# A change to a kernel

A Trainium2 kernel in raw Bass. Each change is traced through the code before it is run; then its result is given, and at the end why.

## The inputs

From the reference program:

~~~python
kernel_name = 'mk_vit_tower_cls_d2_tok_img1024_r4_789cba'
~~~

The reference program's inputs, by name, type and shape:

~~~text
x: float32 [128, 3, 84, 84]
cls_tok: float32 [1, 1, 256]
L0_tok_pixel_masks: float32 [4, 1, 168, 168]
L0_tok_conv_w: float32 [256, 3, 14, 14]
L0_tok_class_emb: float32 [256]
L0_tok_la_ln_q_g: float32 [256]
L0_tok_la_ln_q_b: float32 [256]
L0_tok_la_wq: float32 [256, 256]
L0_tok_la_ln_kv_g: float32 [256]
L0_tok_la_ln_kv_b: float32 [256]
L0_tok_la_wkv: float32 [256, 512]
L0_tok_la_proj_w: float32 [256, 256]
L0_tok_la_proj_b: float32 [256]
L0_tok_ga_ln_q_g: float32 [256]
L0_tok_ga_ln_q_b: float32 [256]
L0_tok_ga_wq: float32 [256, 256]
L0_tok_ga_ln_kv_g: float32 [256]
L0_tok_ga_ln_kv_b: float32 [256]
L0_tok_ga_wkv: float32 [256, 512]
L0_tok_ga_proj_w: float32 [256, 256]
L0_tok_ga_proj_b: float32 [256]
L0_tok_mod_w: float32 [256, 256]
L0_tok_mod_b: float32 [256]
L0_attn_W_qkv: float32 [256, 768]
L0_attn_b_qkv: float32 [768]
L0_attn_W_out: float32 [256, 256]
L0_attn_b_out: float32 [256]
L0_ffn_ternary_weight: int32 [256, 256]
L0_ffn_bias: float32 [256]
L0_ffn_act_scale: float32 []
L1_attn_Wq: float32 [256, 256]
L1_attn_Wk: float32 [256, 256]
L1_attn_Wv: float32 [256, 256]
L1_attn_Wg: float32 [256, 256]
L1_attn_Wgk1: float32 [256, 16]
L1_attn_Wgk2: float32 [16, 256]
L1_attn_bgk2: float32 [256]
L1_attn_gamma: float32 [256]
L1_attn_beta: float32 [256]
L1_attn_Wout: float32 [256, 256]
L1_ffn_wr: float32 [256]
L1_ffn_br: float32 []
L1_ffn_W1: float32 [8, 256, 1024]
L1_ffn_b1: float32 [8, 1024]
L1_ffn_W2: float32 [8, 1024, 256]
L1_ffn_b2: float32 [8, 256]
~~~

## The kernel

This version passes the check below. Parts that the changes do not touch are left out, as marked.

~~~python
from contextlib import ExitStack
import numpy as np
import concourse.bass as bass
from concourse import mybir
F32 = mybir.dt.float32
I32 = mybir.dt.int32
BF16 = mybir.dt.bfloat16
U32 = mybir.dt.uint32
ALU = mybir.AluOpType
ACT = mybir.ActivationFunctionType
AX = mybir.AxisListType.X
P = 128
C = 256
KC = C // P
IMG, PS = 84, 14
CIN = 3
GRID = IMG // PS
CS = 3
NPW = CS * CS
NW = (GRID // CS) ** 2
NPATCH = NPW * NW
# ... lines 22 to 25 left out
H8, D8 = 8, C // 8
H16, D16 = 16, C // 16
S = NW + 2
RANK = 16
E = 8
F = 1024
FC = F // P
NT = (P * S - E) // P + E
PAY = 2 * C + 1
# ... lines 35 to 42 left out
ROUND = 12582912.0
XBUF = 3
# ... lines 45 to 51 stand in the diff
C_TILE = C_EXP + S * E
C_ROW = C_TILE + NT * E
C_WIDTH = C_ROW + S
C_IOTA = C_WIDTH
# ... lines 56 to 69 stand in the diff
    [81, 82, 87, 91, 112, 113, 116, 130, 144, 191, 198, 209, 209, 215, 215, 222, 225],
    [241, 243, 246, 250, 250, 263, 267, 277, 298, 310, 312, 314, 314, 323, 332, 335, 339],
    [349, 350, 355, 364, 367, 374, 375, 385, 399, 411, 414, 418, 424, 425, 433, 445, 453],
    [454, 465, 465, 482, 505, 536, 573, 573, 605, 671, 866, 954, 1005, 1072, 1170, 1191, 1228],
# ... lines 74 to 95 stand in the diff
    for engine in ("pe", "a", "v", "g"):
        n = 0
        for kind in ["", *(kind for kind, _ in P_STEPS)]:
# ... lines 99 to 102 left out
READY = count_setup()
# ... lines 104 to 111 left out
    for at, _, kind, i in sorted(steps, key=lambda st: st[0:2]):
# ... lines 113 to 129 left out
def build(nc, ap, out):
# ... lines 131 to 133 left out
    with ExitStack() as ctx:
        def sb(name, shape, dt=F32):
            return ctx.enter_context(nc.sbuf_tensor(name, shape, dt))
        def sem(name):
            return ctx.enter_context(nc.semaphore(name))
        bank = {n: ctx.enter_context(nc.psum_tensor(n, [P, 512], F32))
                for n in ("pXm", "pXl", "pConv", "pHT", "pKV", "pT", "pM0", "pM1")}
        pXm, pXl, pConv, pHT, pKV, pT, pM0, pM1 = bank.values()
        cst = sb("cst", [P, C_WIDTH])
# ... lines 143 to 149 stand in the diff
        ga_proj = sb("ga_proj", [P, KC, C])
        mod_w = sb("mod_w", [P, KC, C])
        w_qkv = sb("w_qkv", [P, KC, 3 * C])
        w_out = sb("w_out", [P, KC, C])
# ... lines 154 to 156 left out
        w_gk1 = sb("w_gk1", [P, KC, RANK])
        w_gk2 = sb("w_gk2", [RANK, C])
        w_out1 = sb("w_out1", [P, KC, C])
        vecT = sb("vecT", [P, NVEC + E * FC])
        bc_names = [("proj_b", "L0_tok_la_proj_b", C), ("gproj_b", "L0_tok_ga_proj_b", C), ("mod_b", "L0_tok_mod_b", C),
# ... lines 162 to 165 left out
        bc = {n: sb("bc_" + n, [P, w]) for n, _, w in bc_names}
# ... lines 167 to 172 left out
        pe_sb = sb("pe_sb", [P, RING, C])
        vec_rows = pe_sb[0:NVEC + E * FC, RING - 1, 0:P]
        bnp = sb("bnp", [P, RING, 6])
        mvp = sb("mvp", [P, RING, 2])
        rsp = sb("rsp", [P, RING])
        mhalf = sb("mhalf", [P, 2])
        xhT = sb("xhT", [P, KC, P])
        kv = sb("kv", [P, KVRING, 2 * C])
        cw_raw = kv[:, 0:3, :].rearrange("p a b -> p (a b)")[:, 0:KC * NPIX].rearrange("p (a b) -> p a b", a=KC)
        tw_raw = kv[:, 4, :].rearrange("p (a b) -> p a b", a=KC)
        tw_f = kv[:, 5, :].rearrange("p (a b) -> p a b", a=KC)
        red_sum = sb("red_sum", [P, C])
        red = sb("red", [P, C])
        prod = sb("prod", [P, S, C])
        att = sb("att", [P, NPW * H8])
# ... lines 188 to 190 left out
        lo = agg
        gq = sb("gq", [P, C])
        gkv = sb("gkv", [P, NW, 2 * C])
        pay = sb("pay", [P, S, PAY])
        h = pay[:, :, C:2 * C]
# ... lines 196 to 205 stand in the diff
        k0 = sb("k0", [P, S, C])
        v0 = sb("v0", [P, S, C])
# ... lines 208 to 210 left out
        k1 = sb("k1", [P, S, C])
        vd = sb("vd", [P, S, C])
# ... lines 213 to 218 left out
        LNS = {"cls": 1, "red": NW, "lo": NW, "h0": S, "h1": S, "h2": S, "y": S, "h3": S}
        bn_ = {n: sb("bn_" + n, [P, k, 6]) for n, k in LNS.items()}
        mv_ = {n: sb("mv_" + n, [P, k, 2]) for n, k in LNS.items()}
        rs_ = {n: sb("rs_" + n, [P, k]) for n, k in LNS.items()}
        nrs = sb("nrs", [P, S])
# ... lines 224 to 233 stand in the diff
        keyi = sb("keyi", [P, S], I32)
        keyf = sb("keyf", [P, S])
        keyg = sb("keyg", [P, S])
        hot, rank, tge = (prod[:, t, 0:n] for t, n in enumerate((S * E, S * E, NT * E)))
# ... lines 238 to 253 left out
        b2s = [kv[:, 13 + b, 0:C] for b in range(2)]
        xsT = [kv[:, 5, b * C:(b + 1) * C] for b in range(2)]
        hT = kv[:, 6:8, :].rearrange("p a b -> p (a b)").rearrange("p (c n) -> p c n", c=FC)
        iota = kv[:, 8, 0:P]
        take = kv[:, 9:12, :].rearrange("p a b -> p (a b)").rearrange("p (n t j) -> p n t j", n=2, t=S)
# ... lines 259 to 269 stand in the diff
            stat3 rs3 hat3T_T hat3T_ready qk1_done vg1_done gk1_done qk1_ready vg1_ready gk1_ready
            gk2_done z_ready h3_ready az_ready l1p_ready lsig_ready gate_ready silu_ready stat4 rs4 y_ready stat5 rs5
            yT_T yT_ready out1_done tok_ready
            hot_ready rank_done slot_ready tiles_ready scattered
            w1_in0 w1_in1 w2_in0 w2_in1 x_in0 x_in1 b1_in0 b1_in1 b2_in0 b2_in1 rest_in0 rest_in1 iota_in
# ... lines 275 to 294 stand in the diff
            wi, wj = divmod(w, GRID // CS)
            st = CS * wi + n // CS
# ... lines 297 to 301 left out
        def _(sp):
            sp.dma_start(cw_raw, ap["L0_tok_conv_w"].rearrange("(k p) c r w -> p k (c r w)", p=P)).then_inc(s["convw_in"], 16)
            def load_strip(st):
                sp.dma_start(strip[:, st % XBUF].rearrange("p (c r) w -> p c (r w)", c=CIN), x_dram[st]).then_inc(strip_in[st], 16)
            load_strip(0)
# ... lines 307 to 325 stand in the diff
            sp.dma_start(w_gk2[:, :], ap["L1_attn_Wgk2"]).then_inc(s["wts_in"], 16)
            sp.wait_ge(s["set_g"], READY["blank"])
            sp.dma_start(sorted_rows.rearrange("(t p) n -> p t n", p=P), blank.unsqueeze(1).broadcast_to([P, NT, PAY])).then_inc(s["blank_out"], 16)
            for st in range(XBUF, GRID):
                sp.wait_ge(s["xp_ready"], LAST_OF_STRIP[st - XBUF] + 1)
                load_strip(st)
            sp.wait_ge(s["xp_ready"], NPATCH)
# ... lines 333 to 375 left out
        def _(a):
            count = [0]
            def link(ins):
                count[0] += 1
                ins.then_inc(s["a_step"], 1)
                a.wait_ge(s["a_step"], count[0])
# ... lines 382 to 388 left out
            def x_evac(p):
                if p >= 2:
                    a.wait_ge(s["conv_done"], p - 1)
                a.wait_ge(s["xm_T"], p + 1)
                a.copy(xTm[:, p % 2, :], pXm[0:P, :]).then_inc(s["xm_ready"], 1)
                a.wait_ge(s["xl_T"], p + 1)
                a.copy(xTl[:, p % 2, :], pXl[0:KL, 0:P]).then_inc(s["xl_ready"], 1)
            def step(kind, i):
# ... lines 397 to 422 stand in the diff
                elif kind == "C1":
                    a.wait_ge(s["set_pe"], READY["clsT_T"])
                    for k in range(KC):
                        ins = a.activation(xT[:, k * P:(k + 1) * P], pT[:, k * P:(k + 1) * P], ACT.Identity,
                                           scale=vecT[:, 8 + k:9 + k], bias=vecT[:, 10 + k:11 + k])
                    ins.then_inc(s["set_a"], 1)
                elif kind == "X1":
                    a.wait_ge(s["aggT_T"], NW + 1)
                    a.copy(xT_w[:, 0:C], pHT[:, 0:C]).then_inc(s["aggT_ready"], 1)
                elif kind == "C2":
                    a.wait_ge(s["set_pe"], READY["gq_done"])
# ... lines 434 to 440 stand in the diff
                elif kind == "X0":
                    a.wait_ge(s["score_ready"], NW + 1)
                    a.activation(att[:, 0:NW * H8], att[:, 0:NW * H8], ACT.Exp).then_inc(s["prob_e"], 1)
                elif kind == "W3":
                    a.wait_ge(s["aggT_T"], i + 1)
# ... lines 446 to 456 stand in the diff
                    nt = GROUPS[i][1]
                    a.wait_ge(s[t_], i + 1)
                    a.copy(xT[:, 0:nt * C], pT[:, 0:nt * C]).then_inc(s[r_], 1)
                elif kind == "S8":
                    t0, nt = GROUPS[i]
                    a.wait_ge(s["gk1_done"], i + 1)
                    a.copy(g1T[:, 0:nt * P], pT[0:RANK, 0:nt * P]).then_inc(s["gk1_ready"], 1)
# ... lines 464 to 490 left out
            for slot in range(SLOTS):
                p, q = slot, slot - LAG
                if 0 <= q < NPATCH:
# ... lines 494 to 500 stand in the diff
                steps(slot, 1, 2, 3)
# ... lines 502 to 509 stand in the diff
                if 0 <= q < NPATCH:
                    if q >= KVRING:
                        a.wait_ge(s["agg_ready"], q // NPW - 1)
# ... lines 513 to 523 stand in the diff
                for pair in (1, 3):
                    a.wait_ge(s["hid_done"], 4 * n + pair + 1)
                    for c in (2 * pair, 2 * pair + 1):
                        ins = a.activation(hT[:, c, :], hid[pair][:, (c % 2) * P:(c % 2 + 1) * P], ACT.Relu,
                                           bias=b1s[b][:, c:c + 1])
# ... lines 529 to 543 left out
        def _(g):
            count = [0]
            def link(ins):
                count[0] += 1
                ins.then_inc(s["p_step"], 1)
                g.wait_ge(s["p_step"], count[0])
# ... lines 550 to 552 left out
            def take_patch(p):
                w, st, b, col = patch(p)
# ... lines 555 to 557 left out
                g.tensor_copy(xp[:, p % 2, :].rearrange("p (r w) -> p r w", w=PS), strip[:, b, :, col:col + PS]).then_inc(s["xp_ready"], 1)
# ... lines 559 to 564 left out
            def patch_pool(p):
# ... lines 566 to 571 left out
                    g.tensor_copy(red_sum[:, :], src).then_inc(s["red_added"], 1)
                else:
                    g.wait_ge(s["red_added"], p)
                    g.tensor_tensor(red_sum[:, :], red_sum[:, :], src, ALU.add).then_inc(s["red_added"], 1)
                if n == NPW - 1:
                    if w:
                        g.wait_ge(s["lo_ready"], w)
                    g.wait_ge(s["red_added"], p + 1)
# ... lines 580 to 586 stand in the diff
                    g.wait_ge(s["tern_in"], 16)
                    link(g.tensor_copy(tw_f, tw_raw.bitcast(I32)))
                    g.tensor_scalar(tw_f, tw_f, -1.0, None, ALU.add).then_inc(s["set_g"], 1)
                    g.wait_ge(s["consts_in"], 16)
                    g.tensor_copy(pay[:, :, 2 * C], cst[:, C_ROW:])
# ... lines 592 to 598 stand in the diff
                    t0, nt = GROUPS[i]
                    g.wait_ge(s["h_ready"], t0 + nt - 1) if t0 else g.wait_ge(s["clstok_in"], 32)
                    if i:
                        g.wait_ge(s["tok_ready"], i)
                    g.wait_ge(s["bcs_in"], 16 * len(bc_names))
                    g.tensor_tensor(hb[:, 0:nt, :], h[:, t0:t0 + nt, :], bc["b_out"][:, :].unsqueeze(1).broadcast_to([P, nt, C]), ALU.add).then_inc(s["hb1_ready"], 1)
# ... lines 605 to 621 stand in the diff
                    if i == len(GROUPS) - 1:
                        g.wait_ge(s["gate_ready"], i + 1)
                        g.tensor_tensor(vd[:, 0:t0, :], vd[:, 0:t0, :], gate[:, 0, :].unsqueeze(1).broadcast_to([P, t0, C]),
# ... lines 625 to 677 left out
        def _(pe):
            def product(dst, lhs, w, n0, n1, k0=0):
                for k in range(KC):
                    ins = pe.matmul(dst, lhs(k), w[:, k, n0:n1], start=(k == 0), stop=(k == KC - 1))
                return ins
            def turn(src, dst_bank, at=0):
                for k in range(KC):
                    ins = pe.transpose(dst_bank[:, at + k * P:at + (k + 1) * P], src[:, k * P:(k + 1) * P], ident)
                return ins
            def lhs(k):
                return xT[:, k * P:(k + 1) * P]
            def lhs_w(k):
                return xT_w[:, k * P:(k + 1) * P]
            reader = {}
            def claim(name):
                if name in reader:
                    pe.wait_ge(s[reader[name][0]], reader[name][1])
            def hand(name, signal, value):
                reader[name] = (signal, value)
# ... lines 697 to 720 left out
            def conv(p, chunks):
                if chunks[0] == 0:
                    pe.wait_ge(s["set_a"], READY["convw"])
                    pe.wait_ge(s["xm_ready"], p + 1)
                    pe.wait_ge(s["xl_ready"], p + 1)
                    if p:
                        pe.wait_ge(s["pe_ready"], p)
# ... lines 728 to 730 left out
                    ins = pe.matmul(pConv[:, 0:C], l, cwT[0:k, c, :], start=(c == 0), stop=(c == NCH - 1))
# ... lines 732 to 745 stand in the diff
            def stay_warm(kind, i):
                if i >= WARM_FROM.get(kind[0], NW):
                    for _ in range(FILL.get(kind, 0)):
                        pe.matmul(pXm[:, :], ident, cst[:, 0:512], start=True, stop=True)
            def step(kind, i):
                stay_warm(kind, i)
                if kind == "P1":
                    nv = NVEC + E * FC
# ... lines 754 to 783 stand in the diff
                    product(pM1[:, :], lambda k: avg, w_qkv, 0, 2 * C).then_inc(s["set_pe"], 1)
                    claim("pT")
                    product(pT[:, 0:C], lambda k: avg, w_qkv, 2 * C, 3 * C).then_inc(s["set_pe"], 1)
                    hand("pM1", "set_v", READY["qkv0"])
                    hand("pT", "set_v", READY["qkv1"])
                elif kind == "Z4":
                    pe.wait_ge(wt_in["l1"], 16 * 5)
# ... lines 791 to 793 left out
                elif kind == "Z5":
                    pe.wait_ge(wt_in["l1"], 16 * 5)
                    pe.wait_ge(wt_in["l1"], 16 * 5)
                    claim("pM1")
                    product(pM1[:, :], lambda k: avg, w_vg1, 0, 2 * C).then_inc(s["set_pe"], 1)
                    hand("pM1", "set_v", READY["vg1"])
# ... lines 800 to 827 stand in the diff
                    turn(xh[:, 0, :], pT).then_inc(s["set_pe"], 1)
# ... lines 829 to 849 stand in the diff
                    claim("pHT")
                    turn(agg[:, :], pHT).then_inc(s["aggT_T"], 1)
# ... lines 852 to 877 stand in the diff
                    claim("pHT")
                    turn(agg[:, :], pHT).then_inc(s["aggT_T"], 1)
                    hand("pHT", "aggT_ready", NW + 1)
                elif kind == "X2":
                    pe.wait_ge(s["aggT_ready"], NW + 1)
                    claim("pKV")
                    product(pKV[:, 0:C], lhs_w, ga_proj, 0, C).then_inc(s["proj_done"], 1)
# ... lines 885 to 1062 left out
        def _(v):
            count = [0]
            def link(ins):
                count[0] += 1
                ins.then_inc(s["v_step"], 1)
                v.wait_ge(s["v_step"], count[0])
# ... lines 1069 to 1076 left out
            def scores(q, k, n, heads, d, dst, pr=None):
                pr = prod[:, 0:n, :] if pr is None else pr
                link(v.tensor_tensor(pr, k, q.unsqueeze(1).broadcast_to([P, n, C]), ALU.mult))
                link(v.tensor_reduce(dst.rearrange("p (n h) -> p n h", h=heads), pr.rearrange("p n (h d) -> p n h d", d=d), AX, ALU.add))
            def softmax_shift(a, n, heads):
                an = a.rearrange("p (n h) -> p n h", h=heads)
# ... lines 1083 to 1105 left out
            def softmax_divide(a, n, heads):
                an = a.rearrange("p (n h) -> p n h", h=heads)
# ... lines 1108 to 1125 left out
            def step(kind, i):
                if kind == "C1":
# ... lines 1128 to 1131 left out
                    moments("cls", 0, [h[:, S - 1, :]], "set_v")
                    link(v.tensor_reduce(wrm[:, 0:1], bc["wr"][:, :], AX, ALU.add))
                    link(v.tensor_scalar(wrm[:, 1:2], wrm[:, 0:1], 1.0 / C, None, ALU.mult))
                    v.tensor_scalar(bc["wr"][:, :], bc["wr"][:, :], wrm[:, 1:2], None, ALU.subtract).then_inc(s["set_v"], 1)
# ... lines 1136 to 1161 stand in the diff
                                    ALU.subtract).then_inc(s["set_v"], 1)
                    v.wait_ge(s["set_pe"], READY["qkv_m1"])
                    v.tensor_tensor(w_qkv[:, :, 2 * C:], w_qkv[:, :, 2 * C:], pT[:, 0:C].unsqueeze(1).broadcast_to([P, KC, C]),
                                    ALU.subtract).then_inc(s["set_v"], 1)
                elif kind == "Z4":
                    v.wait_ge(s["set_pe"], READY["qk1_m"])
                    v.tensor_tensor(w_qk1[:, :, :], w_qk1[:, :, :], pM0[:, :].unsqueeze(1).broadcast_to([P, KC, 2 * C]),
                                    ALU.subtract).then_inc(s["set_v"], 1)
                elif kind == "Z5":
                    v.wait_ge(s["set_pe"], READY["vg1_m"])
                    v.tensor_tensor(w_vg1[:, :, :], w_vg1[:, :, :], pM1[:, :].unsqueeze(1).broadcast_to([P, KC, 2 * C]),
                                    ALU.subtract).then_inc(s["set_v"], 1)
# ... lines 1174 to 1206 stand in the diff
                    v.wait_ge(s["prob_e"], i + 1)
                    softmax_divide(att[:, :], NPW, H8)
                    wv = kv[:, w0:w0 + NPW, C:2 * C]
                    link(weigh(att[:, :], wv, NPW, H8, D8, wv))
                elif kind == "L4":
                    w0 = (i % 2) * NPW
                    if i:
                        v.wait_ge(s["loT_T"], i)
                    fold(agg[:, :], NPW, kv[:, w0:w0 + NPW, C:2 * C]).then_inc(s["agg_ready"], 1)
                elif kind == "W4":
                    v.wait_ge(s["proj_done"], i + 1)
                    v.wait_ge(s["redT_T"], i + 1)
                    v.wait_ge(s["redb_ready"], i + 1)
# ... lines 1220 to 1225 stand in the diff
                elif kind == "X0":
                    v.wait_ge(s["gkv_ready"], NW)
                    v.wait_ge(s["set_a"], READY["gq"])
# ... lines 1229 to 1237 stand in the diff
                    link(weigh(a, gv, NW, H8, D8, gv))
                    v.wait_ge(s["loT_T"], NW)
                    fold(agg[:, :], NW, gv).then_inc(s["agg_ready"], 1)
                elif kind == "X2":
                    v.wait_ge(s["proj_done"], NW + 1)
                    v.wait_ge(s["set_g"], READY["clsb"])
                    v.tensor_tensor(h[:, S - 1, :], pKV[:, 0:C], h[:, S - 1, :], ALU.add).then_inc(s["h_ready"], 1)
# ... lines 1245 to 1358 left out
                elif kind == "S11":
# ... lines 1360 to 1369 left out
                    for j in range(nt):
                        ins = v.tensor_scalar(pay[:, t0 + j, 0:C], h[:, t0 + j, :], mv_["h3"][:, t0 + j, 0:1], rs_["h3"][:, t0 + j:t0 + j + 1],
                                              ALU.subtract, ALU.mult)
                    ins.then_inc(s["tok_ready"], 1)
            def steps(slot, *places):
                for place in places:
# ... lines 1376 to 1382 stand in the diff
                    v.bn_aggr(mvp[:, p % RING, :], bnp[:, p % RING, :]).then_inc(s["stats_done"], 1)
                steps(slot, *range(PLACES))
            v.wait_ge(s["tok_ready"], len(GROUPS))
            link(v.tensor_tensor(keys[:, :], keys[:, :], rs_["h3"][:, :], ALU.mult))
# ... lines 1387 to 1477 left out
~~~

## The check

Each version is built for the chip and then run in the instruction-level simulator with its race detector on. The run must end, and the outputs must be finite and agree with the reference within bounds. A version can fail by a data race, a semaphore race, a deadlock, NaN or inf, wrong values, a read of memory that it has not written, or a refusal by the build. The simulator fills memory that was never written with NaN and refuses most reads of bytes that still belong to an earlier tile. The race detector takes semaphore waits and drains, with what follows from them, as order. Queue order serves between TensorE's matmuls and transposes, except in the row-tile case below; on another engine it does not order a compute instruction's write after an earlier compute instruction's read, whatever the distance. It also counts as data races, when nothing orders them, two engines on one PSUM bank and 32-partition quadrant, reads included; two matmuls from different row tiles of one tiling mode into one bank and quadrant; and two Pool instructions in which different Q7 cores both read or both write the same 16 partitions, the cores being counted from each operand's start partition. A wait on an engine's compute instruction covers its earlier compute instructions. Most reads of SBUF or PSUM bytes last written under another tensor's name are refused, padding included.

## Change 1, to the kernel above

~~~diff
--- before.py
+++ after.py
@@ -45,7 +45,7 @@
 RING = 6
 KVRING = 2 * NPW
 NEARLY = 6
-LAG = 3
+LAG = 4
 C_ID, C_U, C_ONE = 0, P, 2 * P
 C_ALIBI = 3 * P
 C_EXP = C_ALIBI + S * H16
@@ -56,14 +56,14 @@
 GROUPS = [(0, 1), (1, 1), (2, 1), (3, 1), (4, 2)]
 VECS = ["la_ln_q_g", "la_ln_q_b", "la_ln_kv_g", "la_ln_kv_b", "ga_ln_q_g", "ga_ln_q_b", "ga_ln_kv_g", "ga_ln_kv_b"]
 NVEC = KC * len(VECS)
-W_STEPS = ["W1", "W2", "L0", "L1", "L2", "L3", "L4", "W3", "W4", "W5", "W6", "W7"]
+W_STEPS = ["W0", "W1", "W2", "L0", "L1", "L2", "L3", "L4", "W3", "W4", "W5", "W6", "W7"]
 X_STEPS = ["X0", "X1", "X2"]
 S_STEPS = ["S1", "S2", "A1", "A2", "A3", "S3", "S4", "S5", "S6", "S7", "S8", "G1", "S9", "G3", "G2", "S10", "S11"]
 W_PLACES = [
-    [140, 147, 153, 169, 173, 173, 191, 194, 198, 211, 223, 230],
-    [243, 246, 290, 290, 290, 295, 295, 310, 310, 331, 338, 345],
-    [350, 375, 384, 391, 391, 401, 418, 419, 420, 435, 452, 454],
-    [460, 488, 522, 605, 652, 739, 947, 973, 1012, 1130, 1153, 1156],
+    [138, 140, 147, 153, 169, 173, 173, 191, 194, 198, 211, 223, 230],
+    [241, 243, 246, 290, 290, 290, 295, 295, 310, 310, 331, 338, 345],
+    [348, 350, 375, 384, 391, 391, 401, 418, 419, 420, 435, 452, 454],
+    [458, 460, 488, 522, 605, 652, 739, 947, 973, 1012, 1130, 1153, 1156],
 ]
 X_PLACES = [1189, 1237, 1237]
 S_PLACES = [
@@ -74,22 +74,17 @@
     [1277, 1394, 1663, 1784, 1884, 1884, 1935, 1975, 2044, 2123, 2331, 2332, 2371, 2399, 2520, 2546, 2962],
 ]
 PLACES = 6
-P_STEPS = [("P1", 4), ("Z0", 8), ("Z1", 22), ("C1", 26), ("T1", 32), ("Z3", 34), ("Z4", 38), ("Z5", 44), ("P2", 50), ("Z2", 56), ("C2", 62), ("Z6", 68), ("Z7", 74)]
+P_STEPS = [("P1", 4), ("C1", 26), ("T1", 32), ("Z3", 34), ("Z4", 38), ("Z5", 44), ("P2", 50), ("C2", 62)]
 SETUP = {
     "": {"pe": ["convw_T"] * NCH, "a": ["convw"] * NCH, "g": ["blank", "blank", "avg"]},
-    "P1": {"pe": ["vecs_T"], "a": ["vecs", "vecq"]},
-    "Z0": {"pe": ["kvfold_b", "kvfold_m"], "a": ["bkv"], "v": ["wkv", "wkv"]},
-    "Z1": {"pe": ["qfold_m"], "v": ["wq"] * (KC + 3)},
+    "P1": {"pe": ["vecs_T"], "a": ["vecs"]},
     "C1": {"v": ["clsstat", "wr", "cls_hat"], "g": ["clsrs"], "pe": ["clsT_T"], "a": ["clsT"]},
     "T1": {"g": ["tern_f"]},
     "P2": {"pe": ["tern_T"], "a": ["tern"]},
-    "Z2": {"pe": ["gkvfold_b", "gkvfold_m"], "a": ["bgkv"], "v": ["gkv", "gkv"]},
     "Z3": {"pe": ["qkv_m0", "qkv_m1"], "v": ["qkv0", "qkv1"]},
     "Z4": {"pe": ["qk1_m"], "v": ["qk1"]},
     "Z5": {"pe": ["vg1_m", "gk1_m"], "v": ["vg1", "gk1"]},
-    "C2": {"pe": ["gq_done"], "a": ["gq"]},
-    "Z6": {"pe": ["bvT_T", "projb_done"], "a": ["bvT"], "v": ["projb0", "projb1"]},
-    "Z7": {"v": ["gsum"], "g": ["clsb"]},
+    "C2": {"pe": ["gq_done"], "a": ["gq"], "g": ["clsb"]},
 }
 def count_setup():
     count = {}
@@ -143,7 +138,7 @@
         ident = cst[:, C_ID:C_ID + P]
         ones = cst[:, C_ONE:C_ONE + P]
         cwT = sb("cwT", [P, NCH, C])
-        la_wq = sb("la_wq", [P, KC, C + H8])
+        la_wq = sb("la_wq", [P, KC, C])
         la_wkv = sb("la_wkv", [P, KC, 2 * C])
         la_proj = sb("la_proj", [P, KC, C])
         ga_wkv = sb("ga_wkv", [P, KC, 2 * C])
@@ -196,10 +191,6 @@
         xh = sb("xh", [P, 2, C])
         xT = sb("xT", [P, 2 * KC * P])
         xTq = xT[:, :].bitcast(BF16)
-        gsum = sb("gsum", [P, H8])
-        vecq = sb("vecq", [P, 4])
-        b_k = sb("b_k", [P, C])
-        b_q = sb("b_q", [P, C + H8])
         wrm = sb("wrm", [P, 2])
         hb = sb("hb", [P, 2, C])
         q0 = sb("q0", [P, 2, C])
@@ -224,10 +215,8 @@
         rsq = sb("rsq", [P, S])
         avg = kv[:, 13, 0:P]
         ga_wq = gkv[:, NW - 1, :].rearrange("p (k n) -> p k n", k=KC)
-        b_v, b_gk, b_gv = k1[:, 0, :], k1[:, 1, :], k1[:, 2, :]
-        b_gkv = k1[:, 1:3, :].rearrange("p a b -> p (a b)")
-        vecB = v0[:, :, :].rearrange("p t c -> p (t c)").rearrange("p (v n) -> p v n", n=P)
-        q_sb = vd[:, S - 2:S, :].rearrange("p a b -> p (a b)")[:, 0:C + H8]
+        xh_w = pay[:, S - 1, 0:C]
+        q_sb = pay[:, S - 2, 0:C]
         xT_w = k1[:, S - 2:S, :].rearrange("p a b -> p (a b)")
         weighed = [prod, arena[:, 2 * KC * F:2 * KC * F + S * C].rearrange("p (t n) -> p t n", t=S)]
         keys = sb("keys", [P, S])
@@ -259,11 +248,11 @@
         blank = kv[:, 14:16, :].rearrange("p a b -> p (a b)")[:, 0:PAY]
         names = """consts_in convw_in vecs_in tern_in wts_in wkv_in bcs_in clstok_in blank_out
             v_step a_step p_step
-            vecB_ready set_pe set_v set_a set_g
-            xp_ready xm_T xl_T xm_ready xl_ready conv_done pe_ready stats_done rstd_done red_added
+            set_pe set_v set_a set_g
+            xp_ready xm_T xl_T xm_ready xl_ready conv_done pe_ready stats_done rstd_done xhat_done red_added
             hT_T hT_ready kv_done kv_ready red_ready
-            redstat redrs redT_T redT_ready q_done q_ready score_ready prob_e agg_ready
-            aggT_T aggT_ready proj_done lo_ready lostat lors loT_T loT_ready redb_ready patch_done h_ready gkv_done gkv_ready
+            redstat redrs redhat redT_T redT_ready q_done q_ready score_ready prob_e agg_ready
+            aggT_T aggT_ready proj_done lo_ready lostat lors lohat loT_T loT_ready redb_ready patch_done h_ready gkv_done gkv_ready
             decayed gain_ready
             stat1 rs1 hat1T_T hat1T_ready hb1_ready qk0_done v0_done qk0_ready v0_ready o0_ready
             o0T_T o0T_ready out0_done h1_ready stat2 rs2 hb2_ready dq_ready dqT_T dqT_ready ffn_done h2_ready
@@ -275,20 +264,19 @@
             take_ready xsT_T xsT_ready hid_done hid_a hid_v y_done res_ready ysb_ready out_done0 out_done1""".split()
         s = {n: sem(n) for n in names}
         strip_in = [sem(f"strip{i}_in") for i in range(GRID)]
-        wt_in = {n: sem(n + "_in") for n in ("wq", "qkv", "l1", "glob")}
+        wt_in = {n: sem(n + "_in") for n in ("qkv", "l1", "glob")}
         block = ctx.enter_context(nc.Block())
         def wsrc(name):
             return ap[name].rearrange("(k p) n -> p k n", p=P)
         def everywhere(row):
             return row.rearrange("(a n) -> a n", a=1).partition_broadcast(P).rearrange("p a n -> p (a n)")
-        first_weights = [(la_wq[:, :, 0:C], "L0_tok_la_wq", "wq"), (w_qkv[:, :, :], "L0_attn_W_qkv", "qkv"),
+        first_weights = [(w_qkv[:, :, :], "L0_attn_W_qkv", "qkv"),
                          (w_qk1[:, :, 0:C], "L1_attn_Wq", "l1"), (w_qk1[:, :, C:], "L1_attn_Wk", "l1"),
                          (w_vg1[:, :, 0:C], "L1_attn_Wv", "l1"), (w_vg1[:, :, C:], "L1_attn_Wg", "l1"),
-                         (w_gk1[:, :, :], "L1_attn_Wgk1", "l1"), (ga_wkv[:, :, :], "L0_tok_ga_wkv", "glob"),
-                         (ga_wq, "L0_tok_ga_wq", "glob"), (la_proj[:, :, :], "L0_tok_la_proj_w", "glob"),
-                         (ga_proj[:, :, :], "L0_tok_ga_proj_w", "glob")]
+                         (w_gk1[:, :, :], "L1_attn_Wgk1", "l1"), (la_wq[:, :, :], "L0_tok_la_wq", "glob"), (ga_wq, "L0_tok_ga_wq", "glob")]
         weights = [(t[:, :, :], n) for t, n in (
-            (w_out, "L0_attn_W_out"), (mod_w, "L0_tok_mod_w"), (w_out1, "L1_attn_Wout"))]
+            (w_out, "L0_attn_W_out"), (la_proj, "L0_tok_la_proj_w"), (mod_w, "L0_tok_mod_w"), (ga_wkv, "L0_tok_ga_wkv"),
+            (w_out1, "L1_attn_Wout"), (ga_proj, "L0_tok_ga_proj_w"))]
         NWTS = len(weights) + 1
         def patch(p):
             w, n = divmod(p, NPW)
@@ -307,19 +295,19 @@
             for i, v in enumerate(VECS):
                 sp.dma_start(vec_rows[KC * i:KC * i + KC, :], ap["L0_tok_" + v].rearrange("(k p) -> k p", p=P)).then_inc(s["vecs_in"], 16)
             sp.dma_start(vec_rows[NVEC:, :], ap["L1_ffn_b1"].rearrange("e (c p) -> (e c) p", p=P)).then_inc(s["vecs_in"], 16)
+            load_strip(1)
+            for t, n, name in first_weights[0:1]:
+                sp.dma_start(t, wsrc(n)).then_inc(wt_in[name], 16)
             sp.dma_start(la_wkv[:, :, :], wsrc("L0_tok_la_wkv")).then_inc(s["wkv_in"], 16)
-            load_strip(1)
+            for t, n, name in first_weights[1:6]:
+                sp.dma_start(t, wsrc(n)).then_inc(wt_in[name], 16)
+            load_strip(2)
             sp.dma_start(h[:, 0, :], everywhere(ap["cls_tok"][0, 0, :])).then_inc(s["clstok_in"], 16)
             sp.dma_start(h[:, S - 1, :], everywhere(ap["L0_tok_class_emb"])).then_inc(s["clstok_in"], 16)
-            for t, n, name in first_weights[0:1]:
-                sp.dma_start(t, wsrc(n)).then_inc(wt_in[name], 16)
-            load_strip(2)
             for n, src, w in bc_names:
                 sp.dma_start(bc[n][:, :], everywhere(ap[src])).then_inc(s["bcs_in"], 16)
-            for t, n, name in first_weights[1:2]:
-                sp.dma_start(t, wsrc(n)).then_inc(wt_in[name], 16)
             sp.dma_start(tw_raw.bitcast(I32), ap["L0_ffn_ternary_weight"].rearrange("(k p) n -> p k n", p=P)).then_inc(s["tern_in"], 16)
-            for t, n, name in first_weights[2:]:
+            for t, n, name in first_weights[6:]:
                 sp.dma_start(t, wsrc(n)).then_inc(wt_in[name], 16)
             for t, n in weights:
                 sp.dma_start(t, wsrc(n)).then_inc(s["wts_in"], 16)
@@ -397,26 +385,6 @@
                 if kind == "P1":
                     a.wait_ge(s["set_pe"], READY["vecs_T"])
                     a.copy(vecT[:, :], pT[:, 0:NVEC + E * FC]).then_inc(s["set_a"], 1)
-                    a.wait_ge(s["set_a"], READY["vecs"])
-                    a.mul(vecq[:, :], vecT[:, 0:4], C ** -0.5).then_inc(s["set_a"], 1)
-                    a.wait_ge(s["set_g"], READY["avg"])
-                    for n, col in enumerate((4, 5, 6, 7, 12, 13, 14, 15)):
-                        a.activation(vecB[:, 4 + n, :], avg if n % 4 < 2 else ones, ACT.Identity,
-                                     scale=vecT[:, col:col + 1]).then_inc(s["vecB_ready"], 1)
-                    a.wait_ge(s["set_a"], READY["vecq"])
-                    for n in range(4):
-                        a.activation(vecB[:, n, :], avg if n < 2 else ones, ACT.Identity,
-                                     scale=vecq[:, n:n + 1]).then_inc(s["vecB_ready"], 1)
-                elif kind == "Z0":
-                    a.wait_ge(s["set_pe"], READY["kvfold_b"])
-                    a.copy(b_k[:, :], pM0[:, 0:C])
-                    a.copy(b_v, pM0[:, C:2 * C]).then_inc(s["set_a"], 1)
-                elif kind == "Z2":
-                    a.wait_ge(s["set_pe"], READY["gkvfold_b"])
-                    a.copy(b_gkv, pM0[:, :]).then_inc(s["set_a"], 1)
-                elif kind == "Z6":
-                    a.wait_ge(s["set_pe"], READY["bvT_T"])
-                    a.copy(xT[:, 0:2 * C], pT[:, :]).then_inc(s["set_a"], 1)
                 elif kind == "P2":
                     a.wait_ge(s["set_pe"], READY["tern_T"])
                     a.copy(twT[:, :, :].rearrange("p k n -> p (k n)"), pM1[:, :]).then_inc(s["set_a"], 1)
@@ -434,7 +402,15 @@
                     a.mul(gq[:, :], pM0[:, 0:C], C ** -0.5).then_inc(s["set_a"], 1)
                 elif kind == "W1":
                     a.wait_ge(s["redT_T"], i + 1)
-                    a.copy(xT_w[:, 0:C], pHT[:, 0:C]).then_inc(s["redT_ready"], 1)
+                    for k in range(KC):
+                        ins = a.activation(xT_w[:, k * P:(k + 1) * P], pHT[:, k * P:(k + 1) * P], ACT.Identity,
+                                           scale=vecT[:, k:k + 1], bias=vecT[:, 2 + k:3 + k])
+                    ins.then_inc(s["redT_ready"], 1)
+                elif kind == "W2":
+                    a.wait_ge(s["q_done"], i + 1)
+                    if i:
+                        a.wait_ge(s["agg_ready"], i)
+                    a.mul(q_sb, pKV[:, 0:C], C ** -0.5).then_inc(s["q_ready"], 1)
                 elif kind == "L3":
                     a.wait_ge(s["score_ready"], i + 1)
                     a.activation(att[:, :], att[:, :], ACT.Exp).then_inc(s["prob_e"], 1)
@@ -446,11 +422,14 @@
                     a.copy(xT_w[:, 0:C], pHT[:, 0:C]).then_inc(s["aggT_ready"], 1)
                 elif kind == "W5":
                     a.wait_ge(s["loT_T"], i + 1)
-                    a.copy(xT_w[:, 0:C], pHT[:, 0:C]).then_inc(s["loT_ready"], 1)
+                    a.copy(xT_w[:, 0:C], pHT[:, 0:C])
+                    for k in range(KC):
+                        ins = a.activation(xT_w[:, C + k * P:C + (k + 1) * P], pHT[:, C + k * P:C + (k + 1) * P],
+                                           ACT.Identity, scale=vecT[:, 12 + k:13 + k], bias=vecT[:, 14 + k:15 + k])
+                    ins.then_inc(s["loT_ready"], 1)
                 elif kind == "W7":
                     a.wait_ge(s["gkv_done"], i + 1)
-                    a.wait_ge(s["lors"], i + 1)
-                    a.activation(gkv[:, i, :], pKV[:, :], ACT.Identity, scale=rs_["lo"][:, i:i + 1]).then_inc(s["gkv_ready"], 1)
+                    a.copy(gkv[:, i, :], pKV[:, :]).then_inc(s["gkv_ready"], 1)
                 elif kind in ("S1", "S3", "S7", "S10"):
                     t_, r_ = {"S1": ("hat1T_T", "hat1T_ready"), "S3": ("o0T_T", "o0T_ready"),
                               "S7": ("hat3T_T", "hat3T_ready"), "S10": ("yT_T", "yT_ready")}[kind]
@@ -494,7 +473,10 @@
                     if q:
                         a.wait_ge(s["kv_done"], q)
                     a.wait_ge(s["hT_T"], q + 1)
-                    a.copy(xhT[:, :, :].rearrange("p k n -> p (k n)"), pHT[:, 0:C]).then_inc(s["hT_ready"], 1)
+                    for k in range(KC):
+                        ins = a.activation(xhT[:, k, :], pHT[:, k * P:(k + 1) * P], ACT.Identity,
+                                           scale=vecT[:, 4 + k:5 + k], bias=vecT[:, 6 + k:7 + k])
+                    ins.then_inc(s["hT_ready"], 1)
                 steps(slot, 0)
                 if p + 1 < NPATCH:
                     x_evac(p + 1)
@@ -502,8 +484,6 @@
                 if p < NPATCH:
                     if p >= RING:
                         a.wait_ge(s["hT_T"], p - RING + 1)
-                        a.wait_ge(s["red_added"], p - RING + 1)
-                        a.wait_ge(s["stats_done"], p - RING + 1)
                     a.wait_ge(s["conv_done"], p + 1)
                     a.copy(pe_sb[:, p % RING, :], pConv[:, 0:C]).then_inc(s["pe_ready"], 1)
                 steps(slot, 4)
@@ -513,11 +493,9 @@
                     if q == 14:
                         a.wait_ge(s["blank_out"], 16)
                     if q == 13:
-                        a.wait_ge(s["vecB_ready"], 12)
                         a.wait_ge(s["set_pe"], READY["gk1_m"])
                     a.wait_ge(s["kv_done"], q + 1)
-                    a.wait_ge(s["rstd_done"], q + 1)
-                    a.activation(kv[:, q % KVRING, :], pKV[:, :], ACT.Identity, scale=rsp[:, q % RING:q % RING + 1]).then_inc(s["kv_ready"], 1)
+                    a.copy(kv[:, q % KVRING, :], pKV[:, :]).then_inc(s["kv_ready"], 1)
                 steps(slot, 5)
             def tile(b, n, loads):
                 a.wait_ge(s[f"b1_in{b}"], loads)
@@ -580,7 +558,7 @@
                     g.tensor_scalar(red[:, :], red_sum[:, :], 1.0 / NPW, None, ALU.mult).then_inc(s["red_ready"], 1)
                 g.wait_ge(s["stats_done"], p + 1)
                 if p >= RING:
-                    g.wait_ge(s["kv_ready"], p + 1 - RING)
+                    g.wait_ge(s["xhat_done"], p + 1 - RING)
                 rstd(rsp[:, p % RING:p % RING + 1], mvp[:, p % RING, 1:2]).then_inc(s["rstd_done"], 1)
             def step(kind, i):
                 if kind == "T1":
@@ -592,7 +570,7 @@
                 elif kind == "C1":
                     g.wait_ge(s["set_v"], READY["clsstat"])
                     rstd(rs_["cls"][:, 0:1], mv_["cls"][:, 0, 1:2]).then_inc(s["set_g"], 1)
-                elif kind == "W1":
+                elif kind == "W0":
                     g.wait_ge(s["redstat"], i + 1)
                     rstd(rs_["red"][:, i:i + 1], mv_["red"][:, i, 1:2]).then_inc(s["redrs"], 1)
                 elif kind == "S1":
@@ -605,17 +583,14 @@
                     g.wait_ge(s["stat1"], i + 1)
                     rstd(rs_["h0"][:, t0:t0 + nt], mv_["h0"][:, t0:t0 + nt, 1]).then_inc(s["rs1"], 1)
                 elif kind == "W2":
-                    g.wait_ge(s["redT_T"], i + 1)
-                    g.wait_ge(s["redstat"], i + 1)
+                    g.wait_ge(s["redhat"], i + 1)
                     g.wait_ge(s["red_ready"], i + 1)
-                    g.wait_ge(s["set_v"], READY["projb0"])
                     g.tensor_tensor(red[:, :], red[:, :], bc["proj_b"][:, :], ALU.add).then_inc(s["redb_ready"], 1)
                 elif kind == "W4":
                     g.wait_ge(s["lostat"], i + 1)
                     rstd(rs_["lo"][:, i:i + 1], mv_["lo"][:, i, 1:2]).then_inc(s["lors"], 1)
-                elif kind == "Z7":
+                elif kind == "C2":
                     g.wait_ge(s["set_v"], READY["cls_hat"])
-                    g.wait_ge(s["set_v"], READY["projb1"])
                     g.tensor_tensor(h[:, S - 1, :], h[:, S - 1, :], bc["gproj_b"][:, :], ALU.add).then_inc(s["set_g"], 1)
                 elif kind == "G3":
                     t0, nt = GROUPS[i]
@@ -732,14 +707,14 @@
                 if chunks[-1] == NCH - 1:
                     ins.then_inc(s["conv_done"], 1)
             def hat_turn(q):
-                pe.wait_ge(s["pe_ready"], q + 1)
+                pe.wait_ge(s["xhat_done"], q + 1)
                 claim("pHT")
                 turn(pe_sb[:, q % RING, :], pHT).then_inc(s["hT_T"], 1)
                 hand("pHT", "hT_ready", q + 1)
             def kv_product(q):
                 pe.wait_ge(s["hT_ready"], q + 1)
                 if q == 0:
-                    pe.wait_ge(s["set_v"], READY["wkv"])
+                    pe.wait_ge(s["wkv_in"], 16)
                 claim("pKV")
                 product(pKV[:, :], lambda k: xhT[:, k, :], la_wkv, 0, 2 * C).then_inc(s["kv_done"], 1)
                 hand("pKV", "kv_ready", q + 1)
@@ -754,30 +729,6 @@
                     pe.wait_ge(s["vecs_in"], 16 * (len(VECS) + 1))
                     pe.transpose(pT[:, 0:nv], vec_rows, ident[0:nv, 0:nv]).then_inc(s["set_pe"], 1)
                     hand("pT", "set_a", READY["vecs"])
-                elif kind == "Z0":
-                    pe.wait_ge(s["wkv_in"], 16)
-                    pe.wait_ge(s["vecB_ready"], 4)
-                    claim("pM0")
-                    product(pM0[:, :], lambda k: vecB[:, 6 + k, :], la_wkv, 0, 2 * C).then_inc(s["set_pe"], 1)
-                    hand("pM0", "set_a", READY["bkv"])
-                    claim("pM1")
-                    product(pM1[:, :], lambda k: vecB[:, 4 + k, :], la_wkv, 0, 2 * C).then_inc(s["set_pe"], 1)
-                    hand("pM1", "set_v", READY["wkv"])
-                elif kind == "Z1":
-                    pe.wait_ge(wt_in["wq"], 16)
-                    pe.wait_ge(s["vecB_ready"], 12)
-                    claim("pM0")
-                    product(pM0[:, 0:C], lambda k: vecB[:, 2 + k, :], la_wq, 0, C)
-                    product(pM0[:, C:2 * C], lambda k: vecB[:, k, :], la_wq, 0, C).then_inc(s["set_pe"], 1)
-                    hand("pM0", "set_v", READY["wq"])
-                elif kind == "Z2":
-                    pe.wait_ge(wt_in["glob"], 16 * 4)
-                    claim("pM0")
-                    product(pM0[:, :], lambda k: vecB[:, 10 + k, :], ga_wkv, 0, 2 * C).then_inc(s["set_pe"], 1)
-                    hand("pM0", "set_a", READY["bgkv"])
-                    claim("pM1")
-                    product(pM1[:, :], lambda k: vecB[:, 8 + k, :], ga_wkv, 0, 2 * C).then_inc(s["set_pe"], 1)
-                    hand("pM1", "set_v", READY["gkv"])
                 elif kind == "Z3":
                     pe.wait_ge(wt_in["qkv"], 16)
                     claim("pM1")
@@ -800,28 +751,6 @@
                     claim("pT")
                     product(pT[:, 0:RANK], lambda k: avg, w_gk1, 0, RANK).then_inc(s["set_pe"], 1)
                     hand("pT", "set_v", READY["gk1"])
-                elif kind == "Z6":
-                    pe.wait_ge(s["set_a"], READY["bkv"])
-                    pe.wait_ge(s["set_a"], READY["bgkv"])
-                    pe.wait_ge(wt_in["glob"], 16 * 4)
-                    pe.wait_ge(wt_in["glob"], 16 * 4)
-                    claim("pT")
-                    turn(b_v, pT)
-                    turn(b_gv, pT, C).then_inc(s["set_pe"], 1)
-                    hand("pT", "set_a", READY["bvT"])
-                    pe.wait_ge(s["set_a"], READY["bvT"])
-                    claim("pM0")
-                    product(pM0[:, 0:C], lhs, la_proj, 0, C)
-                    product(pM0[:, C:2 * C], lambda k: xT[:, C + k * P:C + (k + 1) * P], ga_proj, 0, C).then_inc(s["set_pe"], 1)
-                    hand("pM0", "set_v", READY["projb1"])
-                elif kind == "P2":
-                    pe.wait_ge(s["set_g"], READY["tern_f"])
-                    claim("pM1")
-                    for k in range(KC):
-                        for o in range(KC):
-                            ins = pe.transpose(pM1[:, k * C + o * P:k * C + (o + 1) * P], tw_f[:, o, k * P:(k + 1) * P], ident)
-                    ins.then_inc(s["set_pe"], 1)
-                    hand("pM1", "set_a", READY["tern"])
                 elif kind == "C1":
                     pe.wait_ge(s["set_v"], READY["cls_hat"])
                     claim("pT")
@@ -829,21 +758,21 @@
                     hand("pT", "set_a", READY["clsT"])
                 elif kind == "C2":
                     pe.wait_ge(s["set_a"], READY["clsT"])
-                    pe.wait_ge(wt_in["glob"], 16 * 4)
+                    pe.wait_ge(wt_in["glob"], 16 * 2)
                     claim("pM0")
                     product(pM0[:, 0:C], lhs, ga_wq, 0, C).then_inc(s["set_pe"], 1)
                     hand("pM0", "set_a", READY["gq"])
                 elif kind == "W1":
-                    pe.wait_ge(s["red_ready"], i + 1)
+                    pe.wait_ge(s["redhat"], i + 1)
                     claim("pHT")
-                    turn(red[:, :], pHT).then_inc(s["redT_T"], 1)
+                    turn(xh_w, pHT).then_inc(s["redT_T"], 1)
                     hand("pHT", "redT_ready", i + 1)
                 elif kind == "W2":
                     pe.wait_ge(s["redT_ready"], i + 1)
                     if i == 0:
-                        pe.wait_ge(s["set_v"], READY["wq"])
+                        pe.wait_ge(wt_in["glob"], 16 * 2)
                     claim("pKV")
-                    product(pKV[:, 0:C + H8], lhs_w, la_wq, 0, C + H8).then_inc(s["q_done"], 1)
+                    product(pKV[:, 0:C], lhs_w, la_wq, 0, C).then_inc(s["q_done"], 1)
                     hand("pKV", "q_ready", i + 1)
                 elif kind == "W3":
                     pe.wait_ge(s["agg_ready"], i + 1)
@@ -852,26 +781,25 @@
                     hand("pHT", "aggT_ready", i + 1)
                 elif kind == "W4":
                     pe.wait_ge(s["aggT_ready"], i + 1)
+                    if i == 0:
+                        pe.wait_ge(s["wts_in"], 16 * NWTS)
                     claim("pKV")
                     product(pKV[:, 0:C], lhs_w, la_proj, 0, C).then_inc(s["proj_done"], 1)
                     hand("pKV", "lo_ready", i + 1)
                 elif kind == "W5":
-                    pe.wait_ge(s["lo_ready"], i + 1)
+                    pe.wait_ge(s["lohat"], i + 1)
                     claim("pHT")
-                    turn(lo[:, :], pHT).then_inc(s["loT_T"], 1)
+                    turn(lo[:, :], pHT)
+                    turn(xh_w, pHT, C).then_inc(s["loT_T"], 1)
                     hand("pHT", "loT_ready", i + 1)
                 elif kind == "W6":
                     pe.wait_ge(s["loT_ready"], i + 1)
-                    if i == 0:
-                        pe.wait_ge(s["wts_in"], 16 * NWTS)
                     claim("pKV")
                     product(pKV[:, 0:C], lhs_w, mod_w, 0, C).then_inc(s["patch_done"], 1)
                     hand("pKV", "h_ready", i + 1)
                 elif kind == "W7":
-                    if i == 0:
-                        pe.wait_ge(s["set_v"], READY["gkv"])
                     claim("pKV")
-                    product(pKV[:, :], lhs_w, ga_wkv, 0, 2 * C).then_inc(s["gkv_done"], 1)
+                    product(pKV[:, :], lambda k: xT_w[:, C + k * P:C + (k + 1) * P], ga_wkv, 0, 2 * C).then_inc(s["gkv_done"], 1)
                     hand("pKV", "gkv_ready", i + 1)
                 elif kind == "X1":
                     pe.wait_ge(s["agg_ready"], NW + 1)
@@ -1136,26 +1064,6 @@
                     v.wait_ge(s["set_g"], READY["clsrs"])
                     v.tensor_scalar(xh[:, 0, :], h[:, S - 1, :], mv_["cls"][:, 0, 0:1], rs_["cls"][:, 0:1],
                                     ALU.subtract, ALU.mult).then_inc(s["set_v"], 1)
-                elif kind == "Z0":
-                    v.wait_ge(s["set_pe"], READY["kvfold_m"])
-                    for k in range(KC):
-                        v.scalar_tensor_tensor(la_wkv[:, k, :], la_wkv[:, k, :], vecT[:, 4 + k:5 + k], pM1[:, :], ALU.mult, ALU.subtract).then_inc(s["set_v"], 1)
-                elif kind == "Z1":
-                    v.wait_ge(s["set_pe"], READY["qfold_m"])
-                    for k in range(KC):
-                        v.scalar_tensor_tensor(la_wq[:, k, 0:C], la_wq[:, k, 0:C], vecq[:, k:k + 1], pM0[:, C:2 * C], ALU.mult, ALU.subtract).then_inc(s["set_v"], 1)
-                    v.tensor_copy(b_q[:, 0:C], pM0[:, 0:C]).then_inc(s["set_v"], 1)
-                    v.wait_ge(s["set_v"], READY["wq"] - 2)
-                    v.wait_ge(s["set_a"], READY["bkv"])
-                    bk = b_k[:, :].unsqueeze(1).broadcast_to([P, KC, C])
-                    v.tensor_tensor(prod[:, 0:KC, :], la_wq[:, :, 0:C], bk, ALU.mult)
-                    link(v.tensor_tensor(prod[:, KC, :], b_q[:, 0:C], b_k[:, :], ALU.mult))
-                    v.tensor_reduce(la_wq[:, :, C:], prod[:, 0:KC, :].rearrange("p k (h d) -> p k h d", d=D8), AX, ALU.add).then_inc(s["set_v"], 1)
-                    v.tensor_reduce(b_q[:, C:], prod[:, KC, :].rearrange("p (h d) -> p h d", d=D8), AX, ALU.add).then_inc(s["set_v"], 1)
-                elif kind == "Z2":
-                    v.wait_ge(s["set_pe"], READY["gkvfold_m"])
-                    for k in range(KC):
-                        v.scalar_tensor_tensor(ga_wkv[:, k, :], ga_wkv[:, k, :], vecT[:, 12 + k:13 + k], pM1[:, :], ALU.mult, ALU.subtract).then_inc(s["set_v"], 1)
                 elif kind == "Z3":
                     v.wait_ge(s["set_pe"], READY["qkv_m0"])
                     v.tensor_tensor(w_qkv[:, :, 0:2 * C], w_qkv[:, :, 0:2 * C], pM1[:, :].unsqueeze(1).broadcast_to([P, KC, 2 * C]),
@@ -1174,33 +1082,22 @@
                     v.wait_ge(s["set_pe"], READY["gk1_m"])
                     v.tensor_tensor(w_gk1[:, :, :], w_gk1[:, :, :], pT[:, 0:RANK].unsqueeze(1).broadcast_to([P, KC, RANK]),
                                     ALU.subtract).then_inc(s["set_v"], 1)
-                elif kind == "Z6":
-                    v.wait_ge(s["set_pe"], READY["projb_done"])
-                    v.wait_ge(s["bcs_in"], 16 * len(bc_names))
-                    v.tensor_tensor(bc["proj_b"][:, :], pM0[:, 0:C], bc["proj_b"][:, :], ALU.add).then_inc(s["set_v"], 1)
-                    v.tensor_tensor(bc["gproj_b"][:, :], pM0[:, C:2 * C], bc["gproj_b"][:, :], ALU.add).then_inc(s["set_v"], 1)
-                elif kind == "Z7":
-                    v.wait_ge(s["set_a"], READY["gq"])
-                    v.wait_ge(s["set_a"], READY["bgkv"])
-                    link(v.tensor_tensor(prod[:, 0, :], gq[:, :], b_gk, ALU.mult))
-                    v.tensor_reduce(gsum[:, :], prod[:, 0, :].rearrange("p (h d) -> p h d", d=D8), AX, ALU.add).then_inc(s["set_v"], 1)
-                elif kind == "W1":
+                elif kind == "W0":
                     v.wait_ge(s["red_ready"], i + 1)
                     moments("red", i, [red[:, :]], "redstat")
-                elif kind == "W2":
-                    v.wait_ge(s["q_done"], i + 1)
+                elif kind == "W1":
                     v.wait_ge(s["redrs"], i + 1)
-                    v.scalar_tensor_tensor(q_sb, pKV[:, 0:C + H8], rs_["red"][:, i:i + 1], b_q[:, :], ALU.mult, ALU.add).then_inc(s["q_ready"], 1)
+                    if i:
+                        v.wait_ge(s["loT_T"], i)
+                    v.tensor_scalar(xh_w, red[:, :], mv_["red"][:, i, 0:1], rs_["red"][:, i:i + 1], ALU.subtract, ALU.mult).then_inc(s["redhat"], 1)
                 elif kind in ("L0", "L1"):
                     n0, n1 = (0, NEARLY) if kind == "L0" else (NEARLY, NPW)
                     w0 = (i % 2) * NPW
                     v.wait_ge(s["q_ready"], i + 1)
                     v.wait_ge(s["kv_ready"], NPW * i + n1)
                     wk = kv[:, w0 + n0:w0 + n1, 0:C]
-                    scores(q_sb[:, 0:C], wk, n1 - n0, H8, D8, att[:, n0 * H8:n1 * H8], wk)
+                    scores(q_sb, wk, n1 - n0, H8, D8, att[:, n0 * H8:n1 * H8], wk)
                 elif kind == "L2":
-                    an = att[:, :].rearrange("p (n h) -> p n h", h=H8)
-                    link(v.tensor_tensor(an, an, q_sb[:, C:].unsqueeze(1).broadcast_to([P, NPW, H8]), ALU.add))
                     softmax_shift(att[:, :], NPW, H8).then_inc(s["score_ready"], 1)
                 elif kind == "L3":
                     w0 = (i % 2) * NPW
@@ -1220,6 +1117,10 @@
                     v.tensor_tensor(lo[:, :], pKV[:, 0:C], red[:, :], ALU.add).then_inc(s["lo_ready"], 1)
                     v.wait_ge(s["lo_ready"], i + 1)
                     moments("lo", i, [lo[:, :]], "lostat")
+                elif kind == "W5":
+                    v.wait_ge(s["redT_T"], i + 1)
+                    v.wait_ge(s["lors"], i + 1)
+                    v.tensor_scalar(xh_w, lo[:, :], mv_["lo"][:, i, 0:1], rs_["lo"][:, i:i + 1], ALU.subtract, ALU.mult).then_inc(s["lohat"], 1)
                 elif kind == "W6":
                     v.wait_ge(s["patch_done"], i + 1)
                     v.tensor_tensor(h[:, i + 1, :], pKV[:, 0:C], bc["mod_b"][:, :], ALU.add).then_inc(s["h_ready"], 1)
@@ -1229,9 +1130,6 @@
                     a = att[:, 0:NW * H8]
                     gk, gv = gkv[:, :, 0:C], gkv[:, :, C:2 * C]
                     scores(gq[:, :], gk, NW, H8, D8, a, gk)
-                    v.wait_ge(s["set_v"], READY["gsum"])
-                    an = a.rearrange("p (n h) -> p n h", h=H8)
-                    link(v.tensor_tensor(an, an, gsum[:, :].unsqueeze(1).broadcast_to([P, NW, H8]), ALU.add))
                     softmax_shift(a, NW, H8).then_inc(s["score_ready"], 1)
                     v.wait_ge(s["prob_e"], NW + 1)
                     softmax_divide(a, NW, H8)
@@ -1376,7 +1274,12 @@
                     for st in PLACE.get(PLACES * slot + place, []):
                         step(*st)
             for slot in range(SLOTS):
-                p = slot - 1
+                p, r = slot - 1, slot - 2
+                if 0 <= r < NPATCH:
+                    v.wait_ge(s["rstd_done"], r + 1)
+                    v.wait_ge(s["red_added"], r + 1)
+                    v.tensor_scalar(pe_sb[:, r % RING, :], pe_sb[:, r % RING, :], mvp[:, r % RING, 0:1], rsp[:, r % RING:r % RING + 1],
+                                    ALU.subtract, ALU.mult).then_inc(s["xhat_done"], 1)
                 if 0 <= p < NPATCH:
                     v.wait_ge(s["pe_ready"], p + 1)
                     link(v.bn_stats(bnp[:, p % RING, :], pe_sb[:, p % RING, :]))
~~~

### Trace

1. Diff in order.
- `LAG` goes 3 to 4. `W_STEPS` gains W0, and each `W_PLACES` row gets a 13th number.
- `P_STEPS` drops Z0, Z1, Z2, Z6 and Z7. `SETUP` drops their names and moves `clsb` to C2.
- SBUF: `la_wq` shrinks. `gsum`, `vecq`, `b_k`, `b_q`, `vecB` and the `b_v` group go. `xh_w` and `q_sb` become slices of `pay`.
- Semaphores: `vecB_ready` goes; `xhat_done`, `redhat` and `lohat` come. The `wq` weight semaphore goes.
- SP: loads are reordered, and `la_proj`, `ga_proj` and `ga_wkv` move to `wts_in`.
- ACT: P1, Z0, Z2 and Z6 folding goes. W1, W5 and `xhT` apply gain and bias, W2 writes `q_sb`, and the kv and gkv evacuations become plain copies.
- Pool: rstd guard on `xhat_done`, W0 instead of W1, W2 waits, Z7 becomes C2.
- PE: `hat_turn` waits `xhat_done`. Branches Z0, Z1, Z2, Z6 and P2 are deleted. The W1, W2, W5 and W7 operands change.
- Vector: Z0, Z1, Z2, Z6 and Z7 go. W0, a new W1, W5 and the per-slot xhat `tensor_scalar` come.

2. Lists. Each `W_PLACES` row now has 13 numbers (first row 138, 140, ..., 230; last 458, 460, ..., 1156), matching 13 `W_STEPS`. This closes.

3. Space. `la_wq` loses 16 floats. `gsum`, `vecq`, `b_k` and `b_q` lose 8, 4, 256 and 264. The new names are slices of existing `pay`. SBUF use falls, so no sum is needed.

4. Who orders PE's read of `avg`? The old chain went through ACT's `a.wait_ge(s["set_g"], READY["avg"])`, now deleted. PE Z3 at place 34 reads `avg` after waiting only `wt_in["qkv"]` and a claim. PE C1 at place 26 comes earlier and waits `set_v >= READY["cls_hat"]`. Vector waited `READY["clsrs"]` before `cls_hat`, and on Pool `clsrs` follows the blank and avg increments. A wait on an engine's compute instruction covers its earlier compute instructions, so the chain reaches `avg`. No race.

5. The new xhat pass, in place on `pe_sb`. At Vector slot 2, r = 0: it waits `rstd_done >= 1` and `red_added >= 1`. Pool's rstd waited `stats_done >= 1`, so `bn_aggr` has completed, and its input came from a linked `bn_stats`. Pool's read of the raw patch is covered by `red_added`. PE's `hat_turn(0)` at slot 4 waits `xhat_done >= 1`. ACT overwrites ring slot 0 at p = 6 after `hT_T >= 1`, which follows xhat, red and stats through that chain. The dropped `red_added` and `stats_done` waits are thus replaced. For r = 35 the counts are 36 everywhere. This holds.

6. `rsp` reuse: Pool at p = 6 waits `xhat_done >= 1`, whose instruction was the reader of `rsp[:, 0]`. The kv copy no longer reads `rsp`. Closed.

7. `xh_w` reuse. Vector W1 writes it after `loT_T >= i`, so PE's previous read is over. W5 waits `redT_T >= i+1` before overwriting. PE reads after `redhat` and `lohat`. `q_sb` is written by ACT W2 after `agg_ready >= i`, which covers Vector's earlier score reads. These columns are later rewritten by S11's `pay[:, t0+j, 0:C]`; nothing visible contradicts them.

8. Weights. W2 waits `wt_in["glob"]` at 32: exactly `la_wq` and `ga_wq` carry "glob". W4 at i = 0 waits `wts_in` at 16 * NWTS, covering `la_proj`, `mod_w` and `ga_wkv`. The "l1" waits are 16 * 5, with five loads. Counts agree.

9. Removed branches against `P_STEPS`. The new list is P1, C1, T1, Z3, Z4, Z5, P2, C2. Does each engine still have the branch for its `SETUP` entry? `"P2": {"pe": ["tern_T"], "a": ["tern"]}` stays. ACT keeps `a.wait_ge(s["set_pe"], READY["tern_T"])` and the copy of `pM1` into `twT`. On PE the hunk deletes Z6 and, right after it, `elif kind == "P2":` with the `tw_f` transposes and `ins.then_inc(s["set_pe"], 1)`. The hunk has 28 lines before and 6 after, and no plus line puts the branch back. PE therefore issues nothing for P2.

10. Numbers, with N = NCH. READY on `set_pe`: `vecs_T` N+1, `clsT_T` N+2, `qkv_m0` N+3, `qkv_m1` N+4, `qk1_m` N+5, `vg1_m` N+6, `gk1_m` N+7, `tern_T` N+8, `gq_done` N+9. Actual increments: N+7 after Z5, then only C2's one, to N+8. The value N+9 never occurs.

11. Who meets ACT's wait for N+8? Only C2's increment can. P2 is place 50, which is slot 8 place 2; C2 is place 62, slot 10 place 2. ACT stops in slot 8 inside `steps(slot, 1, 2, 3)`, before its `a.copy(pe_sb...)` for p = 8, so `pe_ready` stays at 8. PE's `conv(9, ...)` begins with `pe.wait_ge(s["pe_ready"], p)`, p = 9. PE stops there, before slot 10. ACT waits for PE and PE for ACT. The slot loop of PE is left out, but the outcome does not rest on it: if PE did reach C2 first, ACT's C2 would still wait `set_pe >= READY["gq_done"]` = N+9 for ever.

12. Could a race be met before the stop? ACT never reaches its `pM1` read in the ordering of step 11, so it cannot meet Vector's Z5 read of that bank. Earlier claims: Z3 on `pM1`, with `pT` handed by C1 to `clsT`; Z4 on `pM0`; Z5 on `pM1` after `qkv0` and `pT` after `qkv1`. Each is guarded. The Pool C2 add of `gproj_b` comes at slot 10, beyond the stop.

13. Weighing. The rework of the normalisation looks consistently guarded. The certain fault is the lost PE branch for P2: one missing `set_pe` increment, so ACT's P2 wait and PE's conv wait block each other. Wrong `twT` values would only appear if the run got past it, which it cannot. The forecast is a hang.

Verdict before the run: it deadlocks (chance of passing: 3 in 100).

### Result

The version failed with a data race.

~~~text
PsumBankConflict: PSUM bank conflict (core 0): Activation READ(pM1) and the earlier DVE READ(pM1) both use PSUM bank 7, partitions 0-31, and nothing orders them: the earlier instruction is DVE instruction #20 and engine Activation is only synchronized with DVE instructions through #19.
Prior Instruction I-3555 : DVE TensorTensor wait:S[set_pe]>=11 out=[dt.float32@w_vg1_set:[[1024, 128], [1, 1024]]] in=[dt.float32@w_vg1_set:[[1024, 128], [1, 1024]], dt.float32@pM1_set:[[512, 128], [0, 2], [1, 512]]] op=AluOpType.subtract  update:S[set_v]++1
Current Instruction I-345 : ACT TensorCopy wait:S[set_pe]>=13 out=[dt.bfloat16@twT_set:[[512, 128], [1, 512]]] in=[dt.float32@pM1_set:[[512, 128], [1, 512]]]  update:S[set_a]++1
~~~

## Trying a fix

Step 9 found the fault. NCH is 5, so ACT's wait for 13 is `tern_T`, and C2's increment meets it, contrary to step 11. Nothing then orders ACT's `pM1` read after Vector's Z5 read, which waits for 11. PE's P2 branch, with its claim, must return.

~~~diff
--- before.py
+++ after.py
@@ -752,4 +752,12 @@
                     product(pT[:, 0:RANK], lambda k: avg, w_gk1, 0, RANK).then_inc(s["set_pe"], 1)
                     hand("pT", "set_v", READY["gk1"])
+                elif kind == "P2":
+                    pe.wait_ge(s["set_g"], READY["tern_f"])
+                    claim("pM1")
+                    for k in range(KC):
+                        for o in range(KC):
+                            ins = pe.transpose(pM1[:, k * C + o * P:k * C + (o + 1) * P], tw_f[:, o, k * P:(k + 1) * P], ident)
+                    ins.then_inc(s["set_pe"], 1)
+                    hand("pM1", "set_a", READY["tern"])
                 elif kind == "C1":
                     pe.wait_ge(s["set_v"], READY["cls_hat"])
~~~

The claim makes PE wait for Vector's `vg1`, so the transposes and ACT's copy follow Vector's read of `pM1`. The thirteenth `set_pe` increment is now P2's and the fourteenth C2's, as `READY` counts. P2 reads `tw_f` before ACT's later kv evacuation reuses that slot. No space is added. What remains is a fault in the new normalisation that the early stop hid; its printed waits appear to close. Chance of passing: 85 in 100.

The patched version passed the check.

The pass confirms that PE's P2 branch was the missing piece. It cures the fault: `twT` again takes the transposed ternary weights. It gives up nothing the change set out to do, and the printed lines show no other place to mend. The forecast's claim that P2 reads `tw_f` before ACT reuses its slot rests on left-out scheduling lines. The fault in the new normalisation that the forecast named as remaining did not appear in the run. The patched version was not run on a chip.

## Why change 1 failed

The check counts two engines on one PSUM bank and quadrant as a race unless something orders them, reads included. Before the change, `claim("pM1")` held the transposes until Vector had signalled `vg1`, and ACT's copy waited for those transposes. C2 claims only `pM0`, so its increment carries no such order.

A chip would be harmed (not run). The Trainium skill's PSUM page reports ScalarE and VectorE reads colliding with an error and mostly wrong data when they overlap. Without overlap `twT` still takes Z5's product, and ACT's later C2 wait is never met.

The trace in hindsight. Steps 9 and 10 found the deleted branch and the right counts. Step 11 went wrong: "P2 is place 50, which is slot 8 place 2; C2 is place 62, slot 10 place 2" assumed that the listed numbers are final places, six to a slot. The lines that turn these numbers into places are left out, and for the window steps the printed code speaks against it. L4 of the first window is listed at 191, slot 31 by that division, yet ACT at q = 18, slot 22, waits for `agg_ready` 1 before going on, and Vector needs later `pe_ready` counts to reach slot 31; the patched version, which passes, could not run so.

Step 11 then raised the case of PE reaching C2 first, but followed it only to ACT's later wait for N+9. The same increment releases ACT's P2 wait for N+8, and the `pM1` read comes before that hang. Step 12's "ACT never reaches its `pM1` read" is therefore false, and so are step 13's claims that ACT's P2 wait and PE's conv wait block each other and that the run cannot get past it. Step 12's last sentence, which puts Pool's C2 add "at slot 10, beyond the stop", rests on the same division and the same supposed stop, so it is unsupported too.

To carry over. When a removed branch drops one increment of a cumulative semaphore, check which later increment meets each remaining wait, and what the released instruction touches, before forecasting a hang.
